# A change to a kernel

A Trainium2 kernel in raw Bass. Each change is traced through the code before it is run; then its result is given, and at the end why.

## The inputs

From the reference program:

~~~python
kernel_name = 'mk_seq_postln_d1_jaxref_r4_cb6094'
_drawn_inputs = setup_inputs
def setup_inputs(seed: int=0):
    np.random.seed(seed)
    _w = jnp.asarray
    def _L0_attn_setup():
        import jax, jax.numpy as jnp
        import numpy as np
        B, T, D = (4, 1024, 256)
        def _rmsnorm(y, w):
            return y * jax.lax.rsqrt(jnp.mean(y * y, axis=-1, keepdims=True) + 1e-06) * w
        key = jax.random.key(seed)
        ks = jax.random.split(key, 6)
        std = np.sqrt(2.0 / D).astype(np.float32)
        return {'x': jax.random.normal(ks[0], (B, T, D), dtype=jnp.float32), 'Wr': jax.random.normal(ks[1], (D, D), dtype=jnp.float32) * std, 'Wk': jax.random.normal(ks[2], (D, D), dtype=jnp.float32) * std, 'Wv': jax.random.normal(ks[3], (D, D), dtype=jnp.float32) * std, 'Wo': jax.random.normal(ks[4], (D, D), dtype=jnp.float32) * std, 'decay': jnp.ones((D,), dtype=jnp.float32) * 0.99, 'ln_w': jnp.ones((D,), dtype=jnp.float32)}
    _L0_attn_in = _L0_attn_setup()
    def _L0_ffn_setup():
        import jax, jax.numpy as jnp
        import numpy as np
        def _binarize(w):
            alpha = jax.lax.stop_gradient(jnp.mean(jnp.abs(w), axis=1, keepdims=True))
            bw = alpha * jnp.sign(w)
            return w + jax.lax.stop_gradient(bw - w)
        key = jax.random.key(seed)
        k1, k2, k3, k4, k5 = jax.random.split(key, 5)
        D, H = (256, 1024)
        x = jax.random.normal(k1, (64, 196, D), dtype=jnp.float32)
        w1 = jax.random.normal(k2, (H, D), dtype=jnp.float32) * 0.02
        b1 = jax.random.normal(k3, (H,), dtype=jnp.float32) * 0.02
        w2 = jax.random.normal(k4, (D, H), dtype=jnp.float32) * 0.02
        b2 = jax.random.normal(k5, (D,), dtype=jnp.float32) * 0.02
        return {'x': x, 'w1': w1, 'b1': b1, 'w2': w2, 'b2': b2}
    _L0_ffn_in = _L0_ffn_setup()
    _d = {'L0_attn_x': _L0_attn_in['x'], 'L0_attn_Wr': _L0_attn_in['Wr'], 'L0_attn_Wk': _L0_attn_in['Wk'], 'L0_attn_Wv': _L0_attn_in['Wv'], 'L0_attn_Wo': _L0_attn_in['Wo'], 'L0_attn_decay': _L0_attn_in['decay'], 'L0_attn_ln_w': _L0_attn_in['ln_w'], 'L0_ffn_w1': _L0_ffn_in['w1'], 'L0_ffn_b1': _L0_ffn_in['b1'], 'L0_ffn_w2': _L0_ffn_in['w2'], 'L0_ffn_b2': _L0_ffn_in['b2']}
    _x0 = _d['L0_attn_x']
    _d['L0_attn_x'] = jax.random.normal(jax.random.fold_in(jax.random.key(seed), 1), (8, 2048, 256), dtype=_x0.dtype)
    del _x0
    return _d
def setup_inputs(seed=0):
    import zlib
    import numpy as np
    out = dict(_drawn_inputs(seed))
    spreads = {'L0_attn_decay': (0.9900000095367432, 0.2), 'L0_attn_ln_w': (1.0, 0.2)}
    factors = {'L0_ffn_b1': 8.0, 'L0_ffn_b2': 2.923}
    for name, (base, spread) in spreads.items():
        noise = np.random.default_rng([zlib.crc32(name.encode()), seed]).standard_normal(out[name].shape)
        drawn = base * np.exp(spread * noise) if base else spread * noise
        out[name] = jnp.asarray(drawn.astype(out[name].dtype))
    for name, factor in factors.items():
        out[name] = (out[name] * factor).astype(out[name].dtype)
    return out
~~~

## The kernel

This version passes the check below. Parts that the changes do not touch are left out, as marked.

~~~python
import concourse.bass as bass
from concourse import mybir
from contextlib import ExitStack
P = 128
def postln_layer_kernel(nc, x, Wr, Wk, Wv, Wo, decay, ln_w, w1, b1, w2, b2, out):
    fp32, fp16, bf16 = mybir.dt.float32, mybir.dt.float16, mybir.dt.bfloat16
    ALU, ACT, AX = mybir.AluOpType, mybir.ActivationFunctionType, mybir.AxisListType
    B, T, D = x.shape
    H = w1.shape[0]
    CH = 512
    CPB = T // CH
    NCH = B * CPB
    TT = CH // P
    DC = D // P
    HC = H // P
# ... lines 16 to 27 left out
    with ctx:
# ... lines 29 to 48 left out
        decay_f = sb("decay_f", [P, DC, CH])
        clip_g = sb("clip_g", [P, DC, T])
# ... lines 51 to 53 left out
        w1_in = sb("w1_in", [P, HC, D])
        w2_in = sb("w2_in", [P, DC, H])
        w1_sgn = sb("w1_sgn", [P, HC, D], fp16)
        w2_sgn = sb("w2_sgn", [P, DC, H], fp16)
# ... lines 58 to 72 left out
        r_tanh = sb("r_tanh", [P, DC, CH])
        k_sb = sb("k_sb", [P, DC, CH])
        kvg = sb("kvg", [P, DC, CH])
        state = [sb(f"state{n}", [P, DC, CH]) for n in range(2)]
        y = sb("y", [P, DC, CH])
        y_hi = sb("y_hi", [P, DC, CH], fp16)
        y_lo = sb("y_lo", [P, DC, CH], fp16)
# ... lines 80 to 83 left out
        y_sq = sb("y_sq", [P, DC, CH])
        y_sqs = sb("y_sqs", [P, CH])
        ms = sb("ms", [P, TT])
# ... lines 87 to 97 left out
        hid = sb("hid", [P, HC, CH])
        hid_hi = sb("hid_hi", [P, HC, CH], fp16)
        hid_lo = sb("hid_lo", [P, HC, CH], fp16)
        z_t = sb("z_t", [P, DC, CH])
# ... lines 102 to 113 left out
        ps_o = ctx.enter_context(nc.psum_tensor("ps_o", [P, 2, CH], fp32))
        ps_f = ctx.enter_context(nc.psum_tensor("ps_f", [P, 2, CH], fp32))
        ps_r = ctx.enter_context(nc.psum_tensor("ps_r", [P, 3, CH], fp32))
        ps_s = ctx.enter_context(nc.psum_tensor("ps_s", [P, CH], fp32))
        f1_bank = [ps_f[:, 0, :], ps_f[:, 1, :], ps_r[:, 2, :]]
        NF = len(f1_bank)
# ... lines 120 to 125 left out
        ps_wmax = ps_s[:, TT + DC + 1:TT + DC + 7]
# ... lines 127 to 129 left out
        s_wo_in, s_w1_in, s_w2_in = (sem(n) for n in ("wo_in_s", "w1_in_s", "w2_in_s"))
# ... lines 131 to 133 left out
        s_setup_pe, s_setup_ev, s_setup_v, s_setup_a = (sem(n) for n in ("setup_pe", "setup_ev", "setup_v", "setup_a"))
        s_sgn, s_sgn2, s_wcopy, s_ready = sem("sgn_s"), sem("sgn2_s"), sem("wcopy_s"), sem("weights_ready_s")
        s_winv, s_wscl, s_proj_hi, s_alpha = sem("winv_s"), sem("wscl_s"), sem("proj_hi_s"), sem("alpha_s")
        s_clip = sem("clip_s")
# ... lines 138 to 141 left out
        s_xtmp = sem("xtmp_s")
        s_tx, s_xh, s_xl, s_xt = sem("tx_s"), sem("xh_s"), sem("xl_s"), sem("xt_s")
        s_proj, s_r, s_kg, s_kvg = sem("proj_s"), sem("r_s"), sem("kg_s"), sem("kvg_s")
        s_scan, s_y, s_ysq, s_ysqs = sem("scan_s"), sem("y_s"), sem("ysq_s"), sem("ysqs_s")
        s_yq, s_yq2, s_yscl, s_yinv, s_yinv2, s_yh, s_yl = (sem(n) for n in (
# ... lines 147 to 149 left out
        s_o, s_ms, s_rms, s_u = sem("o_s"), sem("ms_s"), sem("rms_s"), sem("u_s")
# ... lines 151 to 154 left out
        s_f1, s_gelu, s_hh, s_hl = sem("f1_s"), sem("gelu_s"), sem("hh_s"), sem("hl_s")
# ... lines 156 to 161 left out
        def steps_of(eng, prologue, step):
            prologue()
            with eng.Fori(0, B - 1) as b:
                for j in range(CPB):
                    step(b * CPB + j, b, j, NCH)
# ... lines 167 to 172 left out
        def tile_groups(left):
            n = HC // 2 if left > 2 else 1
            return [slice(h, h + n) for h in range(0, HC, n)]
        POOL_TILES = [1, 3]
        ACT_TILES = [h for h in range(HC) if h not in POOL_TILES]
        quarter = [slice(0, HC // 4), slice(HC // 4, HC // 2)]
        block = ctx.enter_context(nc.Block())
        @block.sync
        def _(sp):
# ... lines 182 to 193 left out
            sp.dma_start(w1_in[:, :, :], w1.rearrange("(c p) d -> p c d", p=P)).then_inc(s_w1_in, 16)
            sp.dma_start(w2_in[:, :, :], w2.rearrange("(c p) h -> p c h", p=P)).then_inc(s_w2_in, 16)
            load(2, 0, 2)
            load(3, 0, 3)
            def transpose(dst, src):
                return sp.dma_start(dst[:, :, :, :, :].rearrange("p s tt dc t -> p (s tt dc) t"),
                                    src[:, :, :, :].rearrange("p s tt d -> p (s tt d)"), transpose=True)
# ... lines 201 to 220 left out
        def _(pe):
            def transposes(dst, src, c):
                for tt in range(TT):
                    for dc in range(DC):
                        last = nc.tensor.transpose(banks(dst)[:, tt, dc * P:(dc + 1) * P],
                                                   src[:, tt, dc * P:(dc + 1) * P], ident[:, :])
                return last
            def TX(c, b, j, first=False, slot=0):
# ... lines 229 to 232 left out
                transposes(x_bank[slot][:, 0:DC, :], x_in[j], c).then_inc(s_tx, 1)
            def R(c, first, looped=True, ecs=range(DC), slot=0, ms=range(3)):
                if looped:
                    pe.wait_ge(s_xt, 16 * c - 16)
                pe.wait_ge(s_xh, c + 1)
                pe.wait_ge(s_xl, c + 1)
                for ec in ecs:
                    for m in ms:
                        if m == 0 and (ec or slot):
                            pe.wait_ge(s_kg, DC * c + ec)
                        if m == 1 and (ec or slot):
                            pe.wait_ge(s_kvg, DC * c + ec)
                        if m == 2 and (ec or not first):
                            pe.wait_ge(s_r, DC * c + ec)
                        if m == 2 and not ec and looped:
                            pe.wait_ge(s_gelu, HC * c - 2 * HC + 6)
                        if first and not ec:
                            pe.wait_ge(s_setup_ev, m + 1)
                        n = 0
                        for w, xx in ((proj_hi, x_split[slot][0]), (proj_hi, x_split[slot][1]),
                                      (proj_lo, x_split[slot][0])):
                            for dc in range(DC):
                                last = nc.tensor.matmul(ps_r[:, m, :], w[:, m, dc, ec * P:(ec + 1) * P],
                                                        xx[:, :, dc, :], start=(n == 0), stop=(n == 3 * DC - 1))
                                n += 1
                        last.then_inc(s_proj, 1)
            def O(c, k, last_chunk=False):
                dst = o_last if last_chunk else o_tok
                pe.wait_ge(s_ysqs, c + 1)
                for tt in range(TT):
                    last = nc.tensor.matmul(ps_s[:, tt:tt + 1], y_sqs[:, tt * P:(tt + 1) * P], ones_col[:, :],
                                            start=True, stop=True)
                last.then_inc(s_sums, 1)
                pe.wait_ge(s_yh, c + 1)
                pe.wait_ge(s_yl, c + 1)
                if k >= 2 and not last_chunk:
                    pe.wait_ge(s_zadd, c - 1)
                elif k == 1:
                    pe.wait_ge(s_wcopy, 4)
                for tt in range(TT):
                    n = 0
                    for dc in range(DC):
                        for yy, w in ((y_hi, wo_hi), (y_hi, wo_lo), (y_lo, wo_hi)):
                            last = nc.tensor.matmul(dst[:, tt, :], yy[:, dc, tt * P:(tt + 1) * P], w[:, dc, :],
                                                    start=(n == 0), stop=(n == 3 * DC - 1))
                            n += 1
                last.then_inc(s_o, 1)
            def T1(c, j, first):
                pe.wait_ge(s_x1, TT * c + TT)
# ... lines 282 to 288 stand in the diff
                pe.wait_ge(s_x1l, c + 1)
                for hc in tiles:
# ... lines 291 to 297 stand in the diff
                        for n, xx in enumerate((x1_hi, x1_lo)):
                            last = nc.tensor.matmul(f1_bank[hc % NF], w1T[:, dc, hc * P:(hc + 1) * P],
                                                    xx[:, :, dc, :], start=(dc == 0 and n == 0),
                                                    stop=(dc == DC - 1 and n == 1))
                    last.then_inc(s_f1, 1)
            def sum_xbound(c):
                pe.wait_ge(s_xmax, c + 1)
                nc.tensor.matmul(ps_bounds[:, DC:DC + 1], ones_16[:, :], bounds_16[:, DC:DC + 1], start=True,
                                 stop=True).then_inc(s_xbounds, 1)
            def sum_bounds(c, left):
                pe.wait_ge(s_ysq, 2 * c + 2)
                if left > 3:
                    pe.wait_ge(s_xtmp, c + 2)
                nc.tensor.matmul(ps_bounds[:, 0:DC], ones_16[:, :], bounds_16[:, 0:DC], start=True,
                                 stop=True).then_inc(s_bounds, 1)
            def sum_wmax(dst, m, n, maxima):
                pe.wait_ge(s_wmax, maxima)
                nc.tensor.matmul(dst, ones_16[:, :], w_max_16[:, m:m + n], start=True,
                                 stop=True).then_inc(s_wsum, 1)
            def F2(c, left, groups):
# ... lines 318 to 322 left out
                for tiles in groups:
                    for dc in range(DC):
                        for hc in tiles:
# ... lines 326 to 354 left out
            def w1_transposes():
                pe.wait_ge(s_sgn, 1)
                pe.wait_ge(s_setup_v, 2)
                for dc in range(DC):
                    bank = ps_f[:, dc, :].bitcast(fp16)
                    for hc in range(HC):
                        last = nc.tensor.transpose(bank[:, hc * P:(hc + 1) * P],
                                                   w1_sgn[:, hc, dc * P:(dc + 1) * P], ident16[:, :])
                last.then_inc(s_setup_pe, 1)
            def w2_transposes():
                pe.wait_ge(s_sgn2, 1)
                pe.wait_ge(s_u, TT)
                for half in range(2):
                    bank = ps_o[:, half, :].bitcast(fp16)
                    for h4 in range(HC // 2):
                        for dc in range(DC):
                            hc = half * (HC // 2) + h4
                            last = nc.tensor.transpose(bank[:, h4 * D + dc * P:h4 * D + (dc + 1) * P],
                                                       w2_sgn[:, dc, hc * P:(hc + 1) * P], ident16[:, :])
                last.then_inc(s_setup_pe, 1)
            def prologue():
                pe.wait_ge(s_ident, 2)
                TX(0, 0, 0, True)
                sum_xbound(0)
                for n in range(3):
# ... lines 380 to 382 left out
                    else:
                        pe.wait_ge(s_xtmp, 1)
                    sum_wmax(ps_wmax[:, n:n + 1], n, 1, n + 1)
                for n in range(3 * TT):
                    nc.tensor.transpose(ps_f[:, 1, 0:P], ident[:, :], ident[:, :])
                R(0, True, looped=False, ecs=(0,), ms=range(2))
                pe.wait_ge(s_wscl, 3)
                sum_xbound(1)
                R(0, True, looped=False, ecs=(0,), ms=(2,))
                pe.wait_ge(s_setup_ev, 3)
                wo_transposes()
                sum_wmax(ps_womax, 3, 2, 5)
                TX(1, 0, 1, True, slot=1)
                R(0, True, looped=False, ecs=(1,))
# ... lines 397 to 424 stand in the diff
                    F2(i, left, (range(0, 1), range(1, 2)))
                if left == 2:
                    T1(i + 1, (j + 1) % CPB, False)
                if left < 3:
                    F2(i, left, [range(h, h + 2) for h in range(2, HC, 2)])
                if left > 1:
                    F1(i + 1, left - 1, range(0, 2), left > 2)
                T2(i)
                if left > 2:
                    pe.wait_ge(s_ms, i + 2)
                    sum_bounds(i + 2, left)
                    F1(i + 1, left - 1, range(2, 3), True)
                    mid = HC - 2 if left > 3 else HC // 2 + 1
                    F1(i + 1, left - 1, range(3, mid), True)
                    O(i + 2, 2, last_chunk=left == 3)
                    F1(i + 1, left - 1, range(mid, HC - 1), True)
                    if left > 4:
# ... lines 442 to 447 stand in the diff
        @block.scalar
        def _(act):
            def xh(c, j, slot=0):
                act.wait_ge(s_tx, c + 1)
                act.wait_ge(s_xscl, c + 1)
                nc.scalar.activation(flat(x_split[slot][0]), banks(x_bank[slot][:, 0:DC, :]), ACT.Copy,
                                     scale=x_scl[:, j, 0:1]).then_inc(s_xh, 1)
            def r_gates(c, j, ecs=range(DC)):
                act.wait_ge(s_xun, c + 1)
                for ec in ecs:
                    act.wait_ge(s_proj, 6 * c + 3 * ec + 3)
                    nc.scalar.activation(r_tanh[:, ec, :], ps_r[:, 2, :], ACT.Tanh,
                                         scale=x_scl[:, j, 4:5]).then_inc(s_r, 1)
            def ysq(c, ecs=range(DC)):
                for ec in ecs:
                    act.wait_ge(s_y, 2 * c + ec + 1)
                    nc.scalar.activation(y_sq[:, ec, :], y[:, ec, :], ACT.Square,
                                         accum_out=bounds[:, ec:ec + 1]).then_inc(s_ysq, 1)
            def yh(c):
                act.wait_ge(s_yscl, c + 1)
                nc.scalar.activation(y_hi[:, :, :], y[:, :, :], ACT.Copy, scale=y_scl[:, :]).then_inc(s_yh, 1)
# ... lines 469 to 480 left out
            def gelu(c, tiles=range(HC)):
                for hc in tiles:
                    act.wait_ge(s_f1, HC * c + hc + 1)
                    nc.scalar.activation(hid[:, hc, :], f1_bank[hc % NF], ACT.Gelu,
                                         bias=b1c[:, hc:hc + 1],
                                         scale=f1_scale[:, hc:hc + 1]).then_inc(s_gelu, 1)
# ... lines 487 to 496 left out
            def hh(c, part):
                act.wait_ge(s_gelu, HC * c + part.stop)
# ... lines 499 to 509 left out
            nc.scalar.activation(dec_c[:, 1, :], dec_c[:, 0, :], ACT.Sigmoid).then_inc(s_setup_a, 1)
            act.wait_ge(s_setup_v, 1)
            nc.scalar.activation(dec_c[:, 2, :], dec_c[:, 1, :], ACT.Ln).then_inc(s_setup_a, 1)
            xh(0, 0)
            for n in range(3):
                act.wait_ge(s_setup_pe, n + 1)
                act.wait_ge(s_wscl, n + 1)
                nc.scalar.activation(proj_hi[:, n].rearrange("p c e -> p (c e)"), proj_bank[n], ACT.Copy,
                                     scale=w_scl[:, n:n + 1]).then_inc(s_proj_hi, 1)
            def clip_table(n):
                cols = slice(n * CH, (n + 1) * CH)
                for dc in range(DC):
                    nc.scalar.activation(clip_g[:, dc, cols], steps[:, cols], ACT.Exp, bias=log_clip[:, :],
                                         scale=dec_c[:, 2, dc:dc + 1]).then_inc(s_setup_a, 1)
            def wo_split_hi():
                act.wait_ge(s_setup_pe, 4)
                act.wait_ge(s_lnw, 1)
# ... lines 527 to 532 stand in the diff
                    nc.scalar.activation(abs_w1[:, hc, :], w1_in[:, hc, :], ACT.Abs,
                                         accum_out=alpha1[:, hc:hc + 1]).then_inc(s_alpha, 1)
            def alphas2():
                act.wait_ge(s_w2_in, 16)
                for dc in range(DC):
                    nc.scalar.activation(abs_w2[:, dc, :], w2_in[:, dc, :], ACT.Abs,
                                         accum_out=alpha2[:, dc:dc + 1]).then_inc(s_alpha, 1)
            def w1_copies():
                act.wait_ge(s_setup_pe, 5)
                for dc in range(DC):
                    nc.scalar.activation(w1T[:, dc, :], ps_f[:, dc, :].bitcast(fp16), ACT.Copy).then_inc(s_wcopy, 1)
            def w2_copies():
                act.wait_ge(s_setup_pe, 6)
                for half in range(2):
                    dst = w2T[:, half * 4:half * 4 + 4, :].rearrange("p a d -> p (a d)")
                    nc.scalar.activation(dst, ps_o[:, half, :].bitcast(fp16), ACT.Copy).then_inc(s_wcopy, 1)
            def prologue():
                act.wait_ge(s_setup_a, 2)
                act.wait_ge(s_const, 1)
                clip_table(0)
                r_gates(0, 0, (0,))
                wo_split_hi()
# ... lines 555 to 578 stand in the diff
            def step(i, b, j, left):
                if left > 2:
                    r_gates(i + 2, (j + 2) % CPB, (0,))
                    x1h_rows(i + 1, (j + 1) % CPB)
                    hh(i, tile_groups(left)[1])
                    r_gates(i + 2, (j + 2) % CPB, (1,))
                elif left > 1:
                    x1h(i + 1, 2)
                if left > 3:
                    xh_rows(i + 3, (j + 3) % CPB)
                if left > 2:
                    ysq(i + 2, (0,))
                zt(i)
                if left > 2:
                    ysq(i + 2, (1,))
                if left > 3:
                    gelu(i + 1, range(0, 3))
                    yh(i + 2)
                    gelu(i + 1, range(3, HC - 2))
                    hh(i + 1, tile_groups(left - 1)[0])
                    gelu(i + 1, range(HC - 2, HC))
                    norm2(i, j)
                elif left > 1:
                    if left > 2:
                        gelu(i + 1, range(0, 3))
                        yh(i + 2)
                        gelu(i + 1, range(3, 4))
                    for part in tile_groups(left - 1):
                        if part.start > 3 or left == 2:
                            gelu(i + 1, range(part.start, part.stop))
# ... lines 609 to 614 left out
        def _(dve):
            def xmax(c, b, j):
                dve.wait_ge(s_x_in[j], 16 * b + 16)
                nc.vector.tensor_reduce(bounds[:, DC:DC + 1], x_in[j][:, :, :], AX.XY, ALU.max,
                                        apply_absolute_value=True).then_inc(s_xmax, 1)
            def xl(c, j, slot=0):
                dve.wait_ge(s_xh, c + 1)
                nc.vector.scalar_tensor_tensor(out=flat(x_split[slot][1]), in0=banks(x_bank[slot][:, 0:DC, :]),
                                               scalar=x_scl[:, j, 0:1], in1=flat(x_split[slot][0]), op0=ALU.mult,
                                               op1=ALU.subtract).then_inc(s_xl, 1)
            def take_xbound(c, j):
                dve.wait_ge(s_xbounds, c + 1)
                nc.vector.tensor_scalar(x_scl[:, j, 1:2], ps_bounds[:, DC:DC + 1], TINY, 1.0 / TOP, ALU.max,
                                        ALU.mult).then_inc(s_xtmp, 1)
            def take_bounds(c):
                dve.wait_ge(s_bounds, c + 1)
                nc.vector.tensor_reduce(y_q[:, 0:1], ps_bounds[:, 0:DC], AX.X, ALU.add).then_inc(s_yq, 1)
                dve.wait_ge(s_yq, c + 1)
                nc.vector.tensor_scalar(y_q[:, 1:2], y_q[:, 0:1], 1.0 / YTOP ** 2, TINY, ALU.mult,
                                        ALU.max).then_inc(s_yq2, 1)
            def kvs(c, j, ec):
                dve.wait_ge(s_xun, c + 1)
                dve.wait_ge(s_proj, 6 * c + 3 * ec + 1)
                nc.vector.scalar_tensor_tensor(out=k_sb[:, ec, :], in0=ps_r[:, 0, :], scalar=x_scl[:, j, 2:3],
                                               in1=clip_g[:, ec, j * CH:(j + 1) * CH], op0=ALU.mult,
                                               op1=ALU.mult).then_inc(s_kg, 1)
                dve.wait_ge(s_proj, 6 * c + 3 * ec + 2)
                dve.wait_ge(s_kg, DC * c + ec + 1)
                nc.vector.scalar_tensor_tensor(out=kvg[:, ec, :], in0=ps_r[:, 1, :], scalar=x_scl[:, j, 3:4],
                                               in1=k_sb[:, ec, :], op0=ALU.mult,
                                               op1=ALU.mult).then_inc(s_kvg, 1)
            def scans(c, j, ec):
                dve.wait_ge(s_kvg, DC * c + ec + 1)
                dve.wait_ge(s_r, DC * c + ec + 1)
                first = state[(j + 1) % 2][:, ec, CH - 1:CH] if j % CPB else 0.0
                nc.vector.tensor_tensor_scan(state[j % 2][:, ec, :], decay_f[:, ec, :], kvg[:, ec, :], first,
                                             ALU.mult, ALU.add).then_inc(s_scan, 1)
                dve.wait_ge(s_scan, 2 * c + ec + 1)
                nc.vector.scalar_tensor_tensor(out=y[:, ec, :], in0=r_tanh[:, ec, :], scalar=1.0,
                                               in1=state[j % 2][:, ec, :], op0=ALU.add,
                                               op1=ALU.mult).then_inc(s_y, 1)
            def yl(c):
                dve.wait_ge(s_yh, c + 1)
                nc.vector.scalar_tensor_tensor(out=y_lo[:, :, :], in0=y[:, :, :], scalar=y_scl[:, :],
                                               in1=y_hi[:, :, :], op0=ALU.mult,
                                               op1=ALU.subtract).then_inc(s_yl, 1)
            def mean_sq(c):
                dve.wait_ge(s_sums, c + 1)
                nc.vector.tensor_scalar(ms[:, :], ps_s[:, 0:TT], 1.0 / D, 4.0 * EPS_RMS, ALU.mult,
                                        ALU.add).then_inc(s_ms, 1)
            def residual1(c, j, src=o_tok):
                dve.wait_ge(s_rms, c + 1)
                dve.wait_ge(s_o, c + 1)
                for tt in range(TT):
                    nc.vector.scalar_tensor_tensor(out=u[:, tt, :], in0=src[:, tt, :], scalar=rms[:, tt:tt + 1],
# ... lines 670 to 679 left out
            def norm1(c, b, j):
                dve.wait_ge(s_urstd, c + 1)
                dve.wait_ge(s_stored[j], 16 * b + 16)
                for tt in range(TT):
                    nc.vector.tensor_scalar(res[j][:, tt, :], u[:, tt, :], u_mv[:, tt, 0:1], u_rstd[:, tt:tt + 1],
                                            ALU.subtract, ALU.mult).then_inc(s_x1, 1)
            def xl_rows(c, j):
                dve.wait_ge(s_xh, c + 1)
                nc.vector.scalar_tensor_tensor(out=x_st[:, 1], in0=x_in[j][:, :, :], scalar=x_scl[:, j, 0:1],
                                               in1=x_st[:, 0], op0=ALU.mult, op1=ALU.subtract).then_inc(s_xl, 1)
            def x1l_rows(c, j):
                dve.wait_ge(s_x1h, c + 1)
                nc.vector.scalar_tensor_tensor(out=x1_st[:, 1], in0=res[j][:, :, :], scalar=X1S,
                                               in1=x1_st[:, 0], op0=ALU.mult, op1=ALU.subtract).then_inc(s_x1l, 1)
            def x1l(c):
                dve.wait_ge(s_x1h, c + 1)
                nc.vector.scalar_tensor_tensor(out=flat(x1_lo), in0=banks(ps_f[:, :, :]), scalar=X1S,
                                               in1=flat(x1_hi), op0=ALU.mult,
                                               op1=ALU.subtract).then_inc(s_x1l, 1)
            def hl(c, part, tail=None):
# ... lines 700 to 703 left out
                else:
                    dve.wait_ge(s_hh, HC * (NCH - 2) + len(ACT_TILES) * tail + ACT_TILES.index(part.start) + 1)
                nc.vector.scalar_tensor_tensor(out=hid_lo[:, part, :], in0=hid[:, part, :], scalar=hid_scale[:, :],
                                               in1=hid_hi[:, part, :], op0=ALU.mult,
                                               op1=ALU.subtract).then_inc(s_hl, part.stop - part.start)
# ... lines 709 to 711 left out
            def zstats(c, j, between=None):
# ... lines 713 to 715 left out
                if between is not None:
                    mean_sq(between)
# ... lines 718 to 723 left out
            def link(ins):
                done[0] += 1
                ins.then_inc(chain, 1)
                dve.wait_ge(chain, done[0])
            def proj_scale(n):
# ... lines 729 to 731 left out
                link(nc.vector.tensor_scalar(w_inv[:, n:n + 1], ps_wmax[:, n:n + 1], TINY, 1.0 / TOP, ALU.max, ALU.mult))
                nc.vector.reciprocal(w_scl[:, n:n + 1], w_inv[:, n:n + 1]).then_inc(s_wscl, 1)
            xmax(0, 0, 0)
            dve.wait_ge(s_decay_in, 16)
            dve.wait_ge(s_setup_a, 1)
            nc.vector.tensor_scalar_max(dec_c[:, 1, :], dec_c[:, 1, :], CLIP_DEC).then_inc(s_setup_v, 1)
# ... lines 738 to 743 left out
            xl(0, 0)
            for n in range(3):
                dve.wait_ge(s_proj_hi, n + 1)
                nc.vector.scalar_tensor_tensor(out=proj_lo[:, n].rearrange("p c e -> p (c e)"), in0=proj_bank[n],
                                               scalar=w_scl[:, n:n + 1],
                                               in1=proj_hi[:, n].rearrange("p c e -> p (c e)"), op0=ALU.mult,
                                               op1=ALU.subtract).then_inc(s_setup_ev, 1)
# ... lines 751 to 755 left out
                nc.vector.tensor_reduce(w_max[:, 4:5], lnw_c[:, :], AX.X, ALU.max,
                                        apply_absolute_value=True).then_inc(s_wmax, 1)
            def wo_scale():
                dve.wait_ge(s_wsum, 4)
                link(nc.vector.tensor_scalar_max(w_max[:, 3:5], ps_womax, TINY_ROOT))
                link(nc.vector.tensor_scalar(w_max[:, 3:4], w_max[:, 3:4], w_max[:, 4:5], 1.0 / TOP, ALU.mult,
                                             ALU.mult))
                nc.vector.tensor_copy(wo_inv[:, :], w_max[:, 3:4])
                link(nc.vector.reciprocal(w_scl[:, 3:4], w_max[:, 3:4]))
                nc.vector.tensor_scalar(lnw_scl[:, :], lnw_c[:, :], w_scl[:, 3:4], None, ALU.mult).then_inc(s_lnw, 1)
            def wo_split_lo():
                dve.wait_ge(s_wo_hi, DC)
                for dc in range(DC):
                    last = nc.vector.scalar_tensor_tensor(out=wo_lo[:, dc, :], in0=ps_f[:, 1, dc * D:(dc + 1) * D],
# ... lines 770 to 780 stand in the diff
                                                    in1=b1c[:, :], op0=ALU.mult, op1=ALU.max))
                link(nc.vector.tensor_tensor(hid_bound[:, 1, :], hid_bound[:, 0, :], alpha1[:, :], ALU.add))
                nc.vector.tensor_reduce(w_max[:, 5:6], hid_bound[:, 1, :], AX.X, ALU.max).then_inc(s_wmax, 1)
                nc.vector.tensor_scalar_mul(f1_scale[:, :], alpha1[:, :], 1.0 / (D * X1S)).then_inc(s_ready, 1)
            def hidden_scale():
                dve.wait_ge(s_wsum, 5)
                link(nc.vector.tensor_scalar_max(w_max[:, 5:6], ps_wmax[:, 5:6], TINY))
                link(nc.vector.reciprocal(w_scl[:, 5:6], w_max[:, 5:6]))
                nc.vector.tensor_scalar_mul(hid_scale[:, :], w_scl[:, 5:6], HTOP).then_inc(s_ready, 1)
                nc.vector.tensor_scalar(alpha2[:, :], alpha2[:, :], w_max[:, 5:6], 1.0 / (H * HTOP), ALU.mult,
                                        ALU.mult).then_inc(s_alpha, 1)
            def prologue():
                xmax(1, 0, 1)
                wo_maxima()
                take_xbound(1, 1)
                dve.wait_ge(s_clip, DC)
                kvs(0, 0, 0)
                wo_scale()
                scans(0, 0, 0)
                xl(1, 1, slot=1)
# ... lines 801 to 827 stand in the diff
            def step(i, b, j, left):
                parts = tile_groups(left)
                if left > 1:
                    residual1(i + 1, (j + 1) % CPB, o_tok if left > 2 else o_last)
                if left > 3:
                    take_xbound(i + 3, (j + 3) % CPB)
                if left == 2:
                    for part in parts[:2]:
                        hl(i, part, 0)
                if left > 1:
                    ustats(i + 1)
                if left > 2:
                    kvs(i + 2, (j + 2) % CPB, 0)
                if left > 1:
                    norm1(i + 1, b + (j + 1) // CPB, (j + 1) % CPB)
                if left > 2:
# ... lines 844 to 847 left out
                    scans(i + 2, (j + 2) % CPB, 0)
                    kvs(i + 2, (j + 2) % CPB, 1)
                    scans(i + 2, (j + 2) % CPB, 1)
# ... lines 851 to 858 left out
                if left > 2:
                    take_bounds(i + 2)
                zadd(i, j)
                if left > 2:
                    yl(i + 2)
                zstats(i, j, i + 2 if left > 2 else None)
                if left > 4:
                    xmax(i + 4, b + 1, j)
# ... lines 867 to 871 left out
        def _(pool):
            def scales(c, j):
                pool.wait_ge(s_xtmp, c + 1)
# ... lines 875 to 878 left out
            def y_scale(c):
                pool.wait_ge(s_yq2, c + 1)
# ... lines 881 to 885 left out
            def ysqs(c):
                pool.wait_ge(s_ysq, 2 * c + 2)
                nc.gpsimd.tensor_tensor(y_sqs[:, :], y_sq[:, 0, :], y_sq[:, 1, :], ALU.add).then_inc(s_ysqs, 1)
            def root_rms(c):
                pool.wait_ge(s_ms, c + 1)
                nc.gpsimd.tensor_tensor(root[:, :], ms[:, :], neg_half[:, :], ALU.pow).then_inc(s_root, 1)
# ... lines 892 to 901 left out
            def hh_odd(c, part):
                pool.wait_ge(s_gelu, HC * c + part.stop)
# ... lines 904 to 932 left out
            pool.wait_ge(s_setup_v, 1)
            for dc in range(DC):
                nc.gpsimd.tensor_scalar(decay_f[:, dc, :], steps[:, 0:CH], 0.0, dec_c[:, 1, dc:dc + 1],
                                        ALU.mult, ALU.add)
            scales(0, 0)
            pool.wait_ge(s_winv, 1)
            unscales(0, 0)
            def clip_min(n):
                for dc in range(DC):
                    pool.wait_ge(s_setup_a, 3 + DC * n + dc)
                    nc.gpsimd.tensor_scalar(clip_g[:, dc, n * CH:(n + 1) * CH], clip_g[:, dc, n * CH:(n + 1) * CH],
                                            1.0, 1.0, ALU.min, ALU.mult).then_inc(s_clip, 1)
            def prologue():
                clip_min(0)
                scales(1, 1)
                unscales(1, 1)
                clip_min(1)
                y_scale(0)
# ... lines 951 to 958 stand in the diff
                y_scale(1)
# ... lines 960 to 965 stand in the diff
                    unscales(i + 3, (j + 3) % CPB)
                if left > 1:
                    root_u(i + 1)
                if left > 2:
                    y_scale(i + 2)
                    y_unscale(i + 2)
                if left > 2:
                    ysqs(i + 2)
                if left > 2:
                    root_rms(i + 2)
                if left in (2, 3):
                    for h in POOL_TILES:
                        hh_odd(i + 1, slice(h, h + 1))
# ... lines 979 to 1001 left out
~~~

## The check

Each version is built for the chip and then run in the instruction-level simulator with its race detector on. The run must end, and the outputs must be finite and agree with the reference within bounds. A version can fail by a data race, a semaphore race, a deadlock, NaN or inf, wrong values, a read of memory that it has not written, or a refusal by the build. The simulator fills memory that was never written with NaN and refuses most reads of bytes that still belong to an earlier tile. The race detector takes semaphore waits and drains, with what follows from them, as order. Queue order serves between TensorE's matmuls and transposes, except in the row-tile case below; on another engine it does not order a compute instruction's write after an earlier compute instruction's read, whatever the distance. It also counts as data races, when nothing orders them, two engines on one PSUM bank and 32-partition quadrant, reads included; two matmuls from different row tiles of one tiling mode into one bank and quadrant; and two Pool instructions in which different Q7 cores both read or both write the same 16 partitions, the cores being counted from each operand's start partition. A wait on an engine's compute instruction covers its earlier compute instructions. Most reads of SBUF or PSUM bytes last written under another tensor's name are refused, padding included.

## Change 1, to the kernel above

~~~diff
--- before.py
+++ after.py
@@ -282,7 +282,7 @@
                 if not first:
                     pe.wait_ge(s_gelu, HC * c)
                 transposes(ps_f[:, :, :], res[j], c).then_inc(s_t1, 1)
-            def F1(c, left, tiles=range(HC), moved=False):
+            def F1(c, left, tiles=range(HC), moved=False, gates=2):
                 if moved:
                     pe.wait_ge(s_x1t, 16 * c + 16)
                 pe.wait_ge(s_x1h, c + 1)
@@ -291,7 +291,7 @@
                     if hc == 0 and moved:
                         pe.wait_ge(s_gelu, HC * c)
                     if hc == NF - 1:
-                        pe.wait_ge(s_r, DC * c + DC * min(left, 2))
+                        pe.wait_ge(s_r, DC * c + DC * min(left, gates))
                     if hc >= NF:
                         pe.wait_ge(s_gelu, HC * c + hc - NF + 1)
                     for dc in range(DC):
@@ -397,28 +397,28 @@
                 R(1, False, looped=False, ecs=(0,), slot=1)
                 pe.wait_ge(s_xtmp, 2)
                 sum_bounds(0, 0)
-                pe.wait_ge(s_setup_v, 2)
+                w1_transposes()
+                R(1, False, looped=False, ecs=(1,), slot=1)
                 O(0, 0)
                 pe.wait_ge(s_ms, 1)
                 sum_xbound(2)
-                w1_transposes()
-                R(1, False, looped=False, ecs=(1,), slot=1)
                 TX(2, 0, 2)
+                pe.wait_ge(s_xtmp, 3)
+                sum_bounds(1, 0)
+                w2_transposes()
+                R(2, False, looped=False, ecs=(0,), ms=range(2))
+                pe.wait_ge(s_yq2, 2)
+                sum_wmax(ps_wmax[:, 5:6], 5, 1, 6)
                 pe.wait_ge(s_wcopy, 2)
                 T1(0, 0, True)
-                pe.wait_ge(s_xtmp, 3)
-                sum_wmax(ps_wmax[:, 5:6], 5, 1, 6)
-                F1(0, NCH, range(NF))
                 pe.wait_ge(s_ready, 2)
-                sum_bounds(1, 0)
-                F1(0, NCH, range(NF, HC))
-                w2_transposes()
                 O(1, 1)
                 pe.wait_ge(s_ms, 2)
                 sum_xbound(3)
+                F1(0, NCH)
+                R(2, False, looped=False, ecs=(0,), ms=(2,))
+                R(2, False, looped=False, ecs=(1,))
             def step(i, b, j, left):
-                if left > 2:
-                    R(i + 2, False)
                 if left > 2:
                     F2(i, left, (range(0, HC // 2), range(HC // 2, HC)))
                 else:
@@ -442,6 +442,8 @@
                         pe.wait_ge(s_ms, i + 3)
                         sum_xbound(i + 4)
                     F1(i + 1, left - 1, range(HC - 1, HC), True)
+                if left > 3:
+                    R(i + 3, False)
                 elif left > 1:
                     F1(i + 1, left - 1, range(2, HC))
             steps_of(pe, prologue, step)
@@ -527,6 +529,9 @@
                 for dc in range(DC):
                     nc.scalar.activation(wo_hi[:, dc, :], ps_f[:, 1, dc * D:(dc + 1) * D], ACT.Copy,
                                          scale=lnw_scl[:, dc:dc + 1]).then_inc(s_wo_hi, 1)
+            def signs(src, dst, landed, done_s):
+                act.wait_ge(landed, 16)
+                nc.scalar.activation(dst[:, :, :], src[:, :, :], ACT.Sign).then_inc(done_s, 1)
             def alphas1():
                 act.wait_ge(s_w1_in, 16)
                 for hc in range(HC):
@@ -555,24 +560,26 @@
                 xh(1, 1, slot=1)
                 clip_table(1)
                 r_gates(0, 0, (1,))
+                signs(w1_in, w1_sgn, s_w1_in, s_sgn)
                 ysq(0)
-                alphas1()
                 r_gates(1, 1, (0,))
                 yh(0)
-                alphas2()
+                w1_copies()
+                r_gates(1, 1, (1,))
                 clip_table(2)
                 clip_table(3)
-                w1_copies()
-                r_gates(1, 1, (1,))
+                signs(w2_in, w2_sgn, s_w2_in, s_sgn2)
+                act.wait_ge(s_ysqs, 1)
+                ysq(1)
                 xh(2, 2)
+                yh(1)
+                w2_copies()
+                alphas1()
+                alphas2()
                 x1h(0, 1)
-                ysq(1)
                 nc.scalar.activation(warm[:, :], ones_col[:, :], ACT.Gelu)
                 act.wait_ge(s_ready, 1)
-                gelu(0, range(NF))
-                yh(1)
-                gelu(0, range(NF, HC))
-                w2_copies()
+                gelu(0)
                 act.wait_ge(s_ready, 2)
                 hh(0, tile_groups(NCH)[0])
                 act.wait_ge(s_alpha, HC + DC + 1)
@@ -770,11 +777,6 @@
                                                           scalar=lnw_scl[:, dc:dc + 1], in1=wo_hi[:, dc, :],
                                                           op0=ALU.mult, op1=ALU.subtract)
                 last.then_inc(s_setup_v, 1)
-            def sign(src, dst, landed, done_s):
-                dve.wait_ge(landed, 16)
-                link(nc.vector.tensor_scalar(dst[:, :, :], src[:, :, :], 0.0, None, ALU.is_lt))
-                nc.vector.scalar_tensor_tensor(out=dst[:, :, :], in0=src[:, :, :], scalar=0.0, in1=dst[:, :, :],
-                                               op0=ALU.is_gt, op1=ALU.subtract).then_inc(done_s, 1)
             def hidden_bound():
                 dve.wait_ge(s_alpha, HC + DC)
                 link(nc.vector.scalar_tensor_tensor(out=hid_bound[:, 0, :], in0=b1c[:, :], scalar=-1.0,
@@ -801,27 +803,25 @@
                 kvs(0, 0, 1)
                 scans(0, 0, 1)
                 wo_split_lo()
-                xmax(2, 0, 2)
                 take_bounds(0)
                 dve.wait_ge(s_clip, 2 * DC)
                 kvs(1, 1, 0)
+                xmax(2, 0, 2)
                 yl(0)
-                sign(w1_in, w1_sgn, s_w1_in, s_sgn)
+                scans(1, 1, 0)
+                kvs(1, 1, 1)
                 mean_sq(0)
-                scans(1, 1, 0)
+                scans(1, 1, 1)
                 take_xbound(2, 2)
                 residual1(0, 0)
+                take_bounds(1)
                 ustats(0)
+                xl(2, 2)
+                norm1(0, 0, 0)
+                yl(1)
                 hidden_bound()
-                kvs(1, 1, 1)
-                norm1(0, 0, 0)
-                scans(1, 1, 1)
+                hidden_scale()
                 x1l(0)
-                xl(2, 2)
-                hidden_scale()
-                take_bounds(1)
-                sign(w2_in, w2_sgn, s_w2_in, s_sgn2)
-                yl(1)
                 mean_sq(1)
                 xmax(3, 0, 3)
                 dve.wait_ge(s_clip, 4 * DC)
@@ -951,8 +951,6 @@
                 y_unscale(0)
                 ysqs(0)
                 root_rms(0)
-                clip_min(2)
-                clip_min(3)
                 scales(2, 2)
                 unscales(2, 2)
                 root_u(0)
@@ -960,6 +958,8 @@
                 y_unscale(1)
                 ysqs(1)
                 root_rms(1)
+                clip_min(2)
+                clip_min(3)
             def step(i, b, j, left):
                 if left > 3:
                     scales(i + 3, (j + 3) % CPB)
~~~

### Trace

1. The diff in order, without judgement.
   - F1 gains `gates=2`, used in the wait on s_r at tile 2.
   - The PE prologue is reordered: w1_transposes and R(1, ec 1) come before O(0,0). w2_transposes and R(2), m = 0 and 1, come before T1(0). F1(0, NCH) runs in one call, and then the rest of R(2) follows. The banks are in ps_f, ps_o, ps_r and ps_s.
   - The PE step loses R(i+2) at its head and gains `if left > 3: R(i + 3, False)` near its end, ahead of an existing `elif`.
   - ACT gains `signs` (ACT.Sign into w1_sgn and w2_sgn), and its prologue is reordered.
   - DVE loses `sign`, and its prologue is reordered.
   - Pool moves clip_min(2) and clip_min(3) later.

2. `gates` defaults to 2, and no printed call passes another value. `DC * c + DC * min(left, gates)` equals the old expression. This closes.

3. Could the new prologue order deadlock at w1_transposes? It waits for s_sgn ≥ 1 and s_setup_v ≥ 2.
   - `signs(w1_in…)` follows r_gates(0,0,(1,)), which needs R(0, ec 1). PE issued that earlier.
   - wo_split_lo supplies the second s_setup_v increment, after scans(0,0,1).
   - R(1, ec 1) needs s_kg ≥ 3, s_kvg ≥ 3 and s_r ≥ 3. These come from kvs(1,1,0) and r_gates(1,1,(0,)), and both follow R(1, ec 0).
   - On DVE, mean_sq(0) waits for the sums of O(0,0). DVE has issued kvs(1,1,1) before that, and PE reaches O(0,0) once yh(0), yl(0) and the squares exist.

   This stretch can proceed.

4. Next is the second stretch on PE. sum_bounds(1) waits for s_ysq ≥ 4.
   - ACT ysq(1) waits for s_ysqs ≥ 1 and s_y ≥ 4, and scans(1,1,1) gives the latter.
   - w2_transposes waits for s_sgn2 and for s_u ≥ 4. residual1(0,0) follows O(0,0), so that is reachable.
   - sum_wmax waits for s_wmax ≥ 6, from hidden_bound, which needs s_alpha ≥ 10. ACT runs alphas1 and alphas2 after w2_copies, whose s_setup_pe ≥ 6 is given by w2_transposes before sum_wmax.
   - hidden_scale needs s_wsum ≥ 5: three, plus one for ps_womax, plus this one.
   - T1(0) needs norm1(0), which precedes hidden_bound on DVE.
   - O(1,1) needs s_wcopy ≥ 4, which w2_copies completes.

   No cycle appears in the printed lines.

5. R(2, ec 0, m = 0 and 1) writes ps_r[:, 0] and ps_r[:, 1]. With ec 0 and slot 0 it has no wait on s_kg or s_kvg. Are the DVE reads in kvs(1,1,1) ordered before it? sum_bounds(1) waited for s_ysq ≥ 4, which follows s_y ≥ 4, scans(1,1,1) and s_kvg ≥ 4. That line closes the question for those reads of kvs(1,1,1).

6. R(2, looped=False, ecs=(0,), ms=(2,)) writes ps_r[:, 2, :], which is also `f1_bank[2]`. F1(0, NCH) just before it writes tiles 0 to 7 into banks 0,1,2,0,1,2,0,1. Tile 5 is therefore in ps_r[:, 2, :], and ACT `gelu(0)` reads it as `f1_bank[5 % 3]` and increments s_gelu to 6. Which wait holds R(2) until that read is over?
   - In F1, tile 5 waits for s_gelu ≥ 3, tile 6 for ≥ 4 and tile 7 for ≥ 5. The value 5 covers gelu tiles 0 to 4 only.
   - R with c = 2 waits for s_xh ≥ 3 and s_xl ≥ 3, both from work before gelu(0).
   - `if m == 2 and (ec or not first)` gives s_r ≥ 4, from r_gates(1,1,(1,)), much earlier on ACT.
   - `if m == 2 and not ec and looped` would give s_gelu ≥ 8*2-16+6 = 6, exactly the read of tile 5. With looped=False it is skipped.

   Nothing printed orders the R(2) matmul after gelu tile 5.

7. Does the old order explain the difference? R(2) used to be R(i+2) at i = 0 with looped at its default True, so the wait for s_gelu ≥ 6 was issued. The moved call loses it. PE writes bank ps_r[:, 2, :] on all four quadrants while ACT may read it. The Trainium skill's PSUM page says different engines on one bank and quadrant at once collide, so a semaphore wait is needed. Here it is missing. Tile 7 itself can start with gelu tile 5 still pending, so the overlap is real.

8. In the loop, R(i+3) at i = 0 has looped True and c = 3, and waits for s_gelu ≥ 8*3-16+6 = 14, which is tile 5 of chunk 1. A middle trip i = 10 has c = 13 and waits for 94 = 8*11+6, again tile 5 of chunk i+1. For ec 1 it waits for s_kg ≥ 2c+1, given by DVE in step i+1 from residual1(i+2), kvs(i+3,0) onward. O(i+2) was issued before R(i+3), so no cycle shows.

9. Control flow at the tail: `elif left > 1` now belongs to `if left > 3`. Lines 167 to 172 are left out, yet the step code plainly treats left values down to 1.
   - At left 4, R runs and the elif is skipped.
   - At left 2, F1(range(2, HC)) runs as before.
   - At left 3, the step has already issued tiles 0 to 7 of chunk i+1. Then the elif issues tiles 2 to 7 again.
   - The repeated tile 2 writes ps_r[:, 2, :] with waits that s_gelu ≥ 8c+5 and s_r already cover, so it races with gelu tile 5 of that chunk.
   - It also adds six to s_f1, so gelu of the last chunk can start on wrong banks. This second fault comes much later in the run.

10. For the remaining places: ACT.Sign writes SBUF fp16 from fp32 SBUF, which is a legal ScalarE form, and the writers of w1_sgn and w2_sgn precede the transposes through s_sgn and s_sgn2. clip_min(2) and clip_min(3) still precede the DVE wait for s_clip ≥ 4*DC: their own waits are only for s_setup_a, and root_rms(1), now ahead of them on Pool, waits for s_ms ≥ 2, which DVE gives with mean_sq(1) before that wait.

11. The forecast weighs two faults. The earlier one is in the prologue: the R(2) m = 2 matmul against gelu tile 5 on ps_r[:, 2, :], with s_gelu waited only to 5. It holds on every schedule, since the detector looks for order. The duplicated F1 at left 3 would give another race and wrong values, but later. A data race on the PSUM bank is expected first.

Verdict before the run: it fails with a data race (chance of passing: 3 in 100).

### Result

The version failed with a data race.

~~~text
PsumBankConflict: PSUM bank conflict (core 0): PE WRITE(ps_r) and the earlier Activation READ(ps_r) both use PSUM bank 6, partitions 0-31, and nothing orders them: the earlier instruction is Activation instruction #56 and engine PE is only synchronized with Activation instructions through #55.
Prior Instruction I-2203 : ACT Activation wait:S[f1_s]>=6 out=[dt.float32@hid_set+2560:[[4096, 128], [1, 512]]] in=[dt.float32@ps_r_set+1024:[[1536, 128], [1, 512]], dt.float32@b1c_set+5:[[8, 128], [1, 1]], dt.float32@f1_scale_set+5:[[8, 128], [1, 1]], 0] func=ActivationFunctionType.Gelu  update:S[gelu_s]++1
Current Instruction I-609 :  PE Matmult wait:S[r_s]>=4 out=[dt.float32@ps_r_set+1024:[[1536, 128], [1, 512]]] in=[dt.float16@x_t_set:[[2048, 128], [256, 4], [1, 128]], dt.float16@proj_hi_set+1024:[[1536, 128], [1, 128]]] start_tensor_calc=True stop_tensor_calc=False tile_size=(128, 128) tile_position=(0, 0) 
~~~

## Trying a fix

Steps 6 and 7 found this fault: Activation #56 is `gelu(0)` tile 5 reading `ps_r[:, 2, :]`, while PE, holding only `s_r` 4, is synchronized through #55, tile 4. A wait for `s_gelu` 6 is owed. Step 9's misplaced `elif` is repaired too.

~~~diff
--- before.py
+++ after.py
@@ -417,4 +417,5 @@
                 sum_xbound(3)
                 F1(0, NCH)
+                pe.wait_ge(s_gelu, 6)
                 R(2, False, looped=False, ecs=(0,), ms=(2,))
                 R(2, False, looped=False, ecs=(1,))
@@ -443,8 +444,8 @@
                         sum_xbound(i + 4)
                     F1(i + 1, left - 1, range(HC - 1, HC), True)
+                elif left > 1:
+                    F1(i + 1, left - 1, range(2, HC))
                 if left > 3:
                     R(i + 3, False)
-                elif left > 1:
-                    F1(i + 1, left - 1, range(2, HC))
             steps_of(pe, prologue, step)
         @block.scalar
~~~

`s_gelu` 6 covers tile 5's read, and `gelu(0)` needs nothing from the waiting matmul. With the `elif` back under `if left > 2`, F1 issues each tile once at left 3. R(i+3) at the end of a step is followed by the next step's F2, the old PE order. The new risk is a later race in the reordered prologue or a left-out wait that the first failure hid, but the unchanged loop order makes a pass likely. Chance of passing: 84 in 100.

The patched version passed the check.

The patched version passed, but was not run on a chip. The wait for `s_gelu` 6 cures the race: the matmul must follow the read of tile 5. The `s_r` 4 named above is only the wait on the matmul itself: PE had also waited for `s_gelu` 5 at tile 7 of F1, which is why the message puts it at #55. The `elif` hunk restores one F1 call per tile at left 3, but no run tested either hunk alone. Given up is the overlap of R(2), m = 2, and the R(2) call behind it, with gelu tile 5. The rest of the reordered prologue stays.

## Why change 1 failed

The deciding rule is in the message and in the Trainium skill's PSUM page: two engines on one bank and quadrant need a semaphore between them. That page measures the collision on trn2, with an error status and mostly wrong data for the reader, and the write could also replace tile 5 before it is read. A chip would therefore be exposed to harm whenever the two overlap.

The trace in hindsight. The forecast was right, and step 6 decided it.

Step 9's second fault follows from the printed step if the left-out lines 167 to 172 call it with left 3, but no run showed it. The first run stopped in the prologue, and the patched version mends the `elif` together with the race. The first result shows that PE got past its prologue waits up to this matmul. The pass of the patched version bears out step 8: R(i + 3) at the end of a step neither deadlocks nor races under the check.

To carry over. When a call moves from a loop into a prologue with a flag such as `looped=False`, list the waits that the flag skips. For each one, look for another wait, direct or through a chain of waits, that still puts the call after the other engines' latest use of each PSUM bank it writes.
